# A change to a kernel

A Trainium2 kernel in raw Bass. Each change is traced through the code before it is run; then its result is given, and at the end why.

## The inputs

The reference program's inputs, by name, type and shape:

~~~text
x: float32 [4, 512, 512]
ctx_2048: float32 [4, 512, 512]
mask_BxS2_bk0: bool [4, 512]
L0_attn_in_proj_w: float32 [2320, 512]
L0_attn_out_proj_w: float32 [512, 1024]
L0_attn_D: float32 [16]
L0_attn_dt_bias: float32 [16]
L0_attn_A_log: float32 [16]
L0_attn_bnorm_w: float32 [128]
L0_attn_cnorm_w: float32 [128]
L0_attn_ln_w: float32 [512]
L0_attn_ln_b: float32 [512]
L0_ffn_W_r: float32 [512, 1]
L0_ffn_b_r: float32 [1]
L0_ffn_W1: float32 [512, 2048]
L0_ffn_b1: float32 [2048]
L0_ffn_W2: float32 [2048, 512]
L0_ffn_b2: float32 [512]
L0_ffn_position_ids: int32 [4, 1024]
L0_ffn_cache_position: int32 [1024]
L1_attn_weight_qkv: float32 [768, 512]
L1_attn_weight_proj: float32 [512, 512]
L1_ffn_w1: float32 [1408, 512]
L1_ffn_w2: float32 [512, 1408]
L1_ffn_w3: float32 [1408, 512]
~~~

## The kernel

This version passes the check below. Parts that the changes do not touch are left out, as marked.

~~~python
from contextlib import ExitStack
import numpy as np
import concourse.bass as bass
from concourse import mybir
F32 = mybir.dt.float32
F32R = mybir.dt.float32r
BF16 = mybir.dt.bfloat16
F8 = mybir.dt.float8e4
U32 = mybir.dt.uint32
U8 = mybir.dt.uint8
U16 = mybir.dt.uint16
ALU = mybir.AluOpType
# ... lines 13 to 16 left out
BATCH, SEQ, D = 4, 512, 512
NT = BATCH * SEQ // P
TPB = SEQ // P
# ... lines 20 to 25 left out
FIRST_TURNS, LAST_TURN = 3, NT - 1
# ... lines 27 to 35 left out
ASCALE = float(AHD) ** -0.5
HID = 1408
KH = HID // P
ABS, QUARTERS = 8, 4
MAGIC = 1.5 * 2.0 ** 23
FP8_MAX = 448.0
HANDED_ON = {"squared": ("bc_squared", NT), "d_mean": ("bc_turned", NT), "e_mean": ("bcT_ready", NT),
             "f_mean": ("pair_done", NT), "e_centred": ("cb_ready", NT), "e_back": ("xs_ready", 2 * NT), "f_centred": ("sums_done", NT),
             "f_scale": ("ex_ready", NT), "f_rounded": ("y_skip", NT), "h_scale": ("x_scaled", NT),
             "oT_lo": ("z_ready", 2 * NT), "wproj_hi": ("yT_hi", 2 * NT), "wproj_lo": ("yT_lo", 2 * NT),
             "h_rounded": ("out_done", NT), "h_gain": ("bc_scaled", NT), "v_ready": ("y_done", 2 * NT),
             "q_step": ("y_gated", 2 * NT), "v_mean": ("y_added", 2 * NT),
             "tops_made": ("z_tanh", 2 * NT), "limits_made": ("dt_log", 3 * NT), "limits_turned": ("bc_rms", 2 * NT),
             "scale_step": ("cum_done", NT), "weighed": ("cum_kept", NT), "picked": ("neg_cum", NT),
# ... lines 50 to 57 stand in the diff
    def __init__(self, engine, sig):
        self.engine, self.sig, self.seen = engine, sig, {}
    def wait_ge(self, name, count):
        if self.seen.get(name, 0) < count:
            self.engine.wait_ge(self.sig(name), count + HANDED_ON.get(name, (name, 0))[1])
            self.seen[name] = count
class Steps:
    def __init__(self):
        self.n = 0
    def next(self):
        self.n += 1
        return self.n
class Banks:
    def __init__(self, banks, held):
# ... lines 72 to 80 left out
        long, after = self.held[key[0]]
# ... lines 82 to 103 left out
def decoder_kernel(nc, x_in, ctx_in, ctxT_in, mask_in, win_in, wout_in, d_in, dtb_in, alog_in, bw_in, cw_in,
                   lnw_in, lnb_in, wr_in, br_in, w1_in, b1_in, w2_in, b2_in, wqkv_in, wproj_in,
                   f1_in, f2_in, f3_in, out):
    with ExitStack() as top:
        signals = {}
        def sig(name):
            name = HANDED_ON.get(name, (name, 0))[0]
            if name not in signals:
                signals[name] = top.enter_context(nc.semaphore(name))
            return signals[name]
        banks = Banks([top.enter_context(nc.psum_tensor(f"bank{i}", [P, 512], F32)) for i in range(8)], {
            "un": (0.5, 4.5), "proj0": (1.5, 7), "proj_x": (2.8, 2), "proj_z": (2.8, 3), "bcT": (0.3, 2.5),
            "sums": (0.6, 2), "cum": (0.3, 2), "pair": (0.3, 2), "off": (0.9, 3), "y": (1.8, 3), "state": (0.9, 3),
            "yT": (0.5, 7.5), "out": (5.5, 2), "u": (0.5, 2.5), "scores": (3.5, 3), "p": (0.5, 3), "read": (2.6, 3),
# ... lines 118 to 141 left out
        un_planes = Region(nc, lo_start, ph.at).ring("un_planes", 2, [P, 2, D], U16)
# ... lines 143 to 147 left out
        un_rows = nc.dram_tensor("un_rows", (NT, P, 2, D), U16)
        y_rows = nc.dram_tensor("y_rows", (NT, 2, P, 2, 512), U16)
# ... lines 150 to 181 left out
        def y_planes(k, n):
            return planes_in(zs[k % 2][:, n * 512:(n + 1) * 512])
        def turned_halves(ap):
            return ap.bitcast(U16).rearrange("p (k r) -> p k r", r=2 * P)
        def turned_y(k, n):
            return banks.of["yT", k, n][:] if k == LAST_TURN else y[k % 2][:, n * 512:(n + 1) * 512]
# ... lines 188 to 242 left out
        before = ph.one("before", [P, P])
# ... lines 244 to 335 left out
        for n in range(NT):
# ... lines 337 to 341 left out
            o_whole.append((("o_begun", n + 1), ("o_added", ADDS[n] + 1), ("o_added", ADDS[n] + 2), last)[s])
            pv_added += [("o_added", ADDS[n] + 1), ("o_added", ADDS[n] + 2), last][:s]
# ... lines 344 to 350 left out
        def tensor_program(e):
# ... lines 352 to 372 left out
            def project(i, n):
# ... lines 374 to 382 left out
                product(bank[:, 0:b - a], [pair for k in range(KD) for pair in thrice(
                    hi[:, k, :], lo[:, k, :], win_hi[:, k, a:b], win_lo[:, k, a:b])]).then_inc(sig("projected"), 1)
            def turn_bc(m):
                bank = banks.claim(w, ("bcT", m), "bcT_ready", m + 1)
                w.wait_ge("bc_scaled", m + 1)
                for n in range(2):
                    made = e.transpose(bank[:, n * P:(n + 1) * P], bc_half(m, n)[:], ident[:])
                made.then_inc(sig("bc_turned"), 1)
            def sums(m):
                bank = banks.claim(w, ("sums", m), "ex_ready", m + 1)
                w.wait_ge("consts", 8)
                w.wait_ge("dt_step", 4 * m + 4)
                logs = dt[m % 2][:, 2, :]
                for n in sums_of(m):
                    made = e.matmul(bank[:, n * NH:(n + 1) * NH], (upto, beyond)[n][:], logs, start=True, stop=True)
                made.then_inc(sig("sums_done"), 1)
# ... lines 399 to 403 left out
            def pair(m):
                bank = banks.claim(w, ("pair", m), "cb_ready", m + 1)
                if m == 1:
                    keep_busy(bank, 8)
                w.wait_ge("bcT_ready", m + 1)
                e.matmul(bank[:, 0:P], cb[:], cT[:], start=True, stop=True).then_inc(sig("pair_done"), 1)
            def off_product(m, n):
                if m % TPB == 0:
                    return
                oi, _ = order_of(m)
                bank = banks.claim(w, ("off", m, n), "off_scaled", 2 * oi + n + 1)
                w.wait_ge("bcT_ready", m + 1)
                w.wait_ge("state_ready", 2 * oi + 2)
                e.matmul(bank[:], cT[:], state[:, n * 512:(n + 1) * 512], start=True, stop=True).then_inc(
                    sig("off_done"), 1)
            def y_product(m, n):
                bank = banks.claim(w, ("y", m, n), "y_added", 2 * m + n + 1)
                w.wait_ge("xs_ready", 2 * m + 2)
                for j in range(NH // 2):
                    h = n * NH // 2 + j
                    w.wait_ge("w_ready", NG * m + h // HG + 1)
                    made = e.matmul(bank[:, j * HD:(j + 1) * HD], wgt[h // HG][:, h % HG, :],
                                    xs[m % 2][:, h * HD:(h + 1) * HD], start=True, stop=True)
                made.then_inc(sig("y_done"), 1)
            def state_product(m):
                if m % TPB == TPB - 1:
                    return
                _, si = order_of(m)
                for n in range(2):
                    bank = banks.claim(w, ("state", m, n), "state_ready", 2 * si + n + 1)
                    w.wait_ge("xs_weighted", si + 1)
                    e.matmul(bank[:], bs[m % 2][:], xs[m % 2][:, n * 512:(n + 1) * 512],
                             start=True, stop=True).then_inc(sig("state_done"), 1)
            def turn_y(k, n):
                bank = banks.claim(w, ("yT", k, n), "yT_lo", 2 * k + n + 1)
                w.wait_ge("y_gated", 2 * k + n + 1)
                turn(bank, y[k % 2][:, n * 512:(n + 1) * 512], 4, ident).then_inc(sig("y_turned"), 1)
            def mix_out(k):
# ... lines 442 to 444 left out
                product(bank[:], [pair for c in range(DI // P) for pair in thrice(
                    yT_hi[:, c * P:(c + 1) * P], yT_lo[:, c * P:(c + 1) * P], wout_hi[:, c, :],
                    wout_lo[:, c, :])]).then_inc(sig("out_done"), 1)
            def turn_u(i):
                bank = banks.claim(w, ("u", i), "uT_hi", NT + i + 1)
                w.wait_ge("u_ready", NT + i + 1)
                turn(bank, b_u[i % 2], KD, ident).then_inc(sig("u_turned"), 1)
            def scores(i):
                b = i // TPB
                bank = banks.claim(w, ("scores", i), "masked", i + 1)
                w.wait_ge("uT_hi", NT + i + 1)
                w.wait_ge(f"ctxT_loaded_{b}", 16)
                uT = b_uT[i % 2]
                product(bank[:], [(uT[:, k * P:(k + 1) * P], wq[:, b, k, :]) for k in range(KD)]).then_inc(
                    sig("scored"), 1)
            turn_un(0)
            project(0, 0)
            project(0, 1)
            project(0, 2)
            project(0, 3)
            running(0)
            sums(0)
            turn_un(1)
            project(0, 4)
# ... lines 469 to 514 stand in the diff
                bank = banks.claim(w, ("p", i), "pT_lo", i + 1)
                w.wait_ge("exped", i + 1)
                turn(bank, sc[i % 3], TPB, ident).then_inc(sig("p_turned"), 1)
            def recall(i):
                b = i // TPB
                bank = banks.claim(w, ("read", i), "x_recalled", i + 1)
                if i in (6, 10, 14):
                    keep_busy(bank, 6)
                w.wait_ge("pT_lo", i + 1)
                for k in range(TPB):
                    w.wait_ge("ctx_lo", 2 * b + k // 2 + 1)
                    cols = slice(k * P, (k + 1) * P)
                    made = product(bank[:], thrice(pT_hi[i % 2][:, cols], pT_lo[:, cols], ctx_hi[:, k, :],
# ... lines 528 to 616 left out
            scores(1)
            turn_p(0)
            turn_limits(0)
            scores(2)
            spread_tops(0)
            turn_p(1)
            for n in range(3, NT + 7):
# ... lines 624 to 631 left out
                if t1 is not None and t1 > 2:
                    scores(t1)
# ... lines 634 to 643 left out
                if t0 is not None:
                    turn_u(t0)
# ... lines 646 to 711 left out
            def turn_o(n):
                bank = banks.claim(w, ("o", n), "oT_lo", n + 1)
                w.wait_ge(*o_whole[n])
                turn(bank, o[n % 2], KD, ident).then_inc(sig("o_turned"), 1)
# ... lines 716 to 732 left out
            def e_product(n):
# ... lines 734 to 737 left out
                product(bank[:], [(eT[:, k * P:(k + 1) * P], wq[:, i // TPB, k, :]) for k in range(KD)]).then_inc(
                    sig("crossed"), 1)
# ... lines 740 to 744 left out
            def turn_last_h(p):
# ... lines 746 to 748 left out
                turn(bank, f_h[(NT - 1) % 2][:, a:b], (b - a) // P, ident).then_inc(sig("o_turned"), 1)
            def f_up(n):
                for p, (a, b) in enumerate(parts):
# ... lines 752 to 757 left out
                    product(bank[:, 0:b - a], [(fqT[n % 6][:, k * P:(k + 1) * P], f3[:, k, a:b]) for k in range(KD)]
                            ).then_inc(sig("h_done"), 1)
# ... lines 760 to 800 left out
        def vector_program(e):
            w, own = Waits(e, sig), Steps()
            def a_stats(g):
# ... lines 804 to 815 left out
            def normal(i):
                b, c = divmod(i, TPB)
                w.wait_ge("stat_step", stats_by(group_of(i)))
                if i:
                    w.wait_ge("uT_lo", i)
                e.tensor_scalar(un[:], x[i][:], a_mv[b % 2][:, c, 0:1], a_rs[b % 2][:, 2, c:c + 1],
                                ALU.subtract, ALU.mult).then_inc(sig("u_ready"), 1)
            def scale_un(i):
                bank = un if i >= FIRST_TURNS else banks.of["un", i]
                w.wait_ge("ln_loaded", 32)
                if i >= FIRST_TURNS:
                    w.wait_ge("un_back", 16 * (i - FIRST_TURNS + 1))
# ... lines 828 to 833 left out
            def low_uT(i):
                w.wait_ge("uT_hi", i + 1)
                e.tensor_tensor(a_uT_lo[i % 2][:].rearrange("p k n -> p (k n)"), un[:],
                                a_uT_hi[i % 2][:].bitcast(F32).rearrange("p k n -> p (k n)"),
                                ALU.subtract).then_inc(sig("uT_lo"), 1)
            def low_piece(n):
                w.wait_ge("win_hi", n + 1)
                hi, lo, _, _ = todo[n]
                e.tensor_tensor(lo, piece_view(n), hi.bitcast(F32), ALU.subtract).then_inc(sig("win_lo"), 1)
            def dt_raw(i):
                bank = banks.of["proj0", i, 0]
                w.wait_ge("x_first", 48)
                w.wait_ge("bc_squared", i + 1)
                if i:
                    w.wait_ge("dt_step", 4 * i)
                e.tensor_tensor(dt[i % 2][:, 0, :], bank[:, 2 * DS:2 * DS + NH], dtb[:], ALU.add).then_inc(
                    sig("dt_step"), 1)
            def scale_bc(i):
                bank = banks.of["proj0", i, 0]
                w.wait_ge("bc_rms", 2 * i + 2)
                for n in range(2):
                    made = e.tensor_scalar(bc_half(i, n)[:], bank[:, n * DS:(n + 1) * DS],
                                           sq[i % 2][:, 2 + n:3 + n], None, ALU.mult)
                made.then_inc(sig("bc_scaled"), 1)
            def turned_bc(m):
# ... lines 859 to 867 left out
            def mask_pair(m):
                w.wait_ge("consts", 8)
                w.wait_ge("pair_done", m + 1)
                e.tensor_tensor(cb[:], banks.of["pair", m][:, 0:P], upto[:], ALU.mult).then_inc(sig("cb_ready"), 1)
            def clamp_decay(m, q):
                w.wait_ge("neg_cum", m + 1)
                w.wait_ge("cum_spread", 16 * (m + 1))
                if m:
                    w.wait_ge("y_done", 2 * (m - 1) + q // 2 + 1)
                for j in range(HG):
                    h = q * HG + j
                    made = e.tensor_scalar(wgt[q][:, j, :], cum_all[:, h, :], neg[m % 2][:, h:h + 1], 0.0, ALU.add, ALU.min)
                made.then_inc(sig("clamped"), 1)
            def weigh_pair(m, q):
                G = NG * m + q
                w.wait_ge("decay_exp", G + 1)
                w.wait_ge("cb_ready", m + 1)
                e.tensor_tensor(wgt[q][:], wgt[q][:], cb[:].unsqueeze(1).broadcast_to([P, HG, P]), ALU.mult).then_inc(
                    sig("w_ready"), 1)
            def scale_off(m, n):
# ... lines 888 to 910 left out
            def gate_z(i, n):
                part = zs[i % 2][:, n * 512:(n + 1) * 512]
                w.wait_ge("z_tanh", 2 * i + n + 1)
                e.scalar_tensor_tensor(out=part, in0=part, scalar=1.0, in1=banks.of["proj_z", i, 3 + n][:],
                                       op0=ALU.add, op1=ALU.mult).then_inc(sig("z_ready"), 1)
# ... lines 916 to 924 left out
            def add_state(m):
# ... lines 926 to 939 left out
            def low_yT(k, n):
                cols = slice(n * 512, (n + 1) * 512)
                w.wait_ge("yT_hi", 2 * k + n + 1)
                e.tensor_tensor(yT_lo[:, cols], turned_y(k, n), yT_hi[:, cols].bitcast(F32),
                                ALU.subtract).then_inc(sig("yT_lo"), 1)
# ... lines 945 to 957 left out
            a_stats(0)
            normal(0)
            scale_un(0)
            low_piece(0)
            low_uT(0)
            low_piece(1)
            low_piece(2)
            a_stats(1)
            dt_raw(0)
            low_piece(3)
            normal(1)
            low_piece(4)
            scale_bc(0)
            scale_un(1)
            gate_z(0, 0)
            low_uT(1)
            gate_z(0, 1)
            w.wait_ge("small_loaded", 48)
            e.tensor_tensor(bcw[:], bw[:], cw[:], ALU.mult).then_inc(sig("mixer_consts"), 1)
            normal(2)
            turned_bc(0)
            clamp_decay(0, 0)
            clamp_decay(0, 1)
# ... lines 981 to 1052 stand in the diff
                    add_state(m)
            dotted = []
            def to_fp8(val, tmp, done, n):
                if n:
                    w.wait_ge(done, n)
                e.tensor_scalar(tmp.bitcast(U32), val.bitcast(U32), 0x7F800000, None, ALU.bitwise_and).then_inc(
                    sig("vector_step"), 1)
                w.wait_ge("vector_step", own.next())
                e.tensor_scalar(tmp, tmp, 2.0 ** -6, 1.5 * 2.0 ** 20, ALU.max, ALU.mult).then_inc(
                    sig("vector_step"), 1)
                w.wait_ge("vector_step", own.next())
                e.tensor_tensor(val, val, tmp, ALU.add).then_inc(sig("vector_step"), 1)
                w.wait_ge("vector_step", own.next())
                e.tensor_tensor(val, val, tmp, ALU.subtract).then_inc(sig(done), 1)
            def mask_scores(i):
# ... lines 1068 to 1072 left out
                e.tensor_tensor_reduce(sc[i % 3][:], banks.of["scores", i][:], hidden[b][:], 1.0, -3e38, ALU.add,
# ... lines 1074 to 1357 left out
            def attend_add(n, t):
# ... lines 1359 to 1362 left out
                else:
                    w.wait_ge("o_added", ADDS[n] + 1)
                w.wait_ge("pv_ready", PVS[n] + t)
                e.tensor_tensor(o[n % 2][:], o[n % 2][:], pv[(PVS[n] + t - 1) % 2][:], ALU.add).then_inc(
                    sig("o_added"), 1)
# ... lines 1368 to 1415 left out
            def f_gate(n, p):
                a, b = parts[p]
                w.wait_ge("g_ready", 3 * n + p + 1)
                w.wait_ge("h_done", 3 * n + p + 1)
# ... lines 1420 to 1434 left out
            def last_quantise():
                a, b = parts[1]
                w.wait_ge("o_turned", NT + 2)
# ... lines 1438 to 1459 left out
            for n in range(NT + 15):
# ... lines 1461 to 1500 left out
                if t5 is not None:
                    add_to_x(t5, "e", "crossed", d_mv[2][t5 % 2], "f", "x_crossed")
# ... lines 1503 to 1518 left out
        def scalar_program(e):
            w = Waits(e, sig)
            def high_piece(n):
                w.wait_ge(f"land_{lands[n]}", 16 * (rounds[n] + 1))
                e.activation(todo[n][0], piece_view(n), ACT.Copy).then_inc(sig("win_hi"), 1)
            def scale_x(i):
                b, c = divmod(i, TPB)
                w.wait_ge("stat_step", more_by(group_of(i)))
                w.wait_ge("u_ready", i + 1)
                e.activation(x[i][:], x[i][:], ACT.Identity, bias=a_rs[b % 2][:, 4, c:c + 1],
                             scale=a_rs[b % 2][:, 3, c:c + 1]).then_inc(sig("x_scaled"), 1)
            def split_un(i):
                if i < FIRST_TURNS:
                    return
# ... lines 1533 to 1542 stand in the diff
                    w.wait_ge("projected", 5 * (i - 1))
                e.activation(a_uT_hi[i % 2][:].rearrange("p k n -> p (k n)"), un[:], ACT.Copy).then_inc(sig("uT_hi"), 1)
            def square_bc(i):
                bank = banks.of["proj0", i, 0]
                w.wait_ge("projected", 5 * i + 1)
                if i:
                    w.wait_ge("bc_turned", i)
                if i >= 2:
                    w.wait_ge("state_done", 2 * state_count(i - 2))
                for n in range(2):
                    made = e.activation(bc_half(i, n)[:], bank[:, n * DS:(n + 1) * DS], ACT.Square,
                                        accum_out=sq[i % 2][:, n:n + 1])
                made.then_inc(sig("bc_squared"), 1)
# ... lines 1556 to 1558 left out
                e.activation(lg, raw, ACT.Abs).then_inc(sig("dt_log"), 1)
                w.wait_ge("dt_log", 3 * i + 1)
                e.activation(lg, lg, ACT.Exp, scale=-1.0).then_inc(sig("dt_log"), 1)
                w.wait_ge("dt_log", 3 * i + 2)
                e.activation(lg, lg, ACT.Ln, bias=1.0).then_inc(sig("dt_log"), 1)
            def keep_xs(i, n):
                w.wait_ge("projected", 5 * i + 2 + n)
                if i >= 2:
                    w.wait_ge("y_done", 2 * (i - 2) + 2)
                    w.wait_ge("y_skip", i - 1)
                    w.wait_ge("state_done", 2 * state_count(i - 2))
                e.activation(xs[i % 2][:, n * 512:(n + 1) * 512], banks.of["proj_x", i, 1 + n][:], ACT.Copy).then_inc(
                    sig("xs_ready"), 1)
# ... lines 1572 to 1578 stand in the diff
                w.wait_ge("sums_done", m + 1)
                if m >= 2:
                    w.wait_ge("off_scaled", 2 * off_count(m - 2))
                    w.wait_ge("xs_weighted", state_count(m - 2))
                if m >= 2:
                    w.wait_ge("clamped", NG * (m - 1))
                e.activation(neg[m % 2][:], banks.of["sums", m][:, 0:NH], ACT.Copy, scale=-1.0).then_inc(
                    sig("neg_cum"), 1)
                cols = slice(0, (sums_of(m)[-1] + 1) * NH)
                e.activation(ex[m % 2][:].rearrange("p a h -> p (a h)")[:, cols], banks.of["sums", m][:, cols],
                             ACT.Exp).then_inc(sig("ex_ready"), 1)
            def keep_cum(i):
                w.wait_ge("cum_done", i + 1)
# ... lines 1592 to 1594 left out
            def exp_decay(m, q):
                G = NG * m + q
                w.wait_ge("clamped", G + 1)
                flat = wgt[q][:].rearrange("p a b -> p (a b)")
                e.activation(flat, flat, ACT.Exp).then_inc(sig("decay_exp"), 1)
            def high_yT(k, n):
                if k == LAST_TURN:
# ... lines 1602 to 1619 left out
            def square_u(i):
                square_rows(i, "u", b_mv[i % 2])
            def square_v(i):
                square_rows(i, "v", c_mv[i % 2])
            def normal_u(i):
                mv = b_mv[i % 2]
                w.wait_ge("u_rstd", 3 * i + 3)
                if i >= 2:
                    w.wait_ge("u_turned", FIRST_TURNS + i - 1)
                e.activation(b_u[i % 2][:], x[i][:], ACT.Identity, bias=mv[:, 4:5], scale=mv[:, 3:4]).then_inc(
                    sig("u_ready"), 1)
            def keep_uT(i):
                w.wait_ge("u_turned", FIRST_TURNS + i + 1)
                if i >= 2:
                    w.wait_ge("scored", i - 1)
                e.activation(b_uT[i % 2][:], banks.of["u", i][:], ACT.Copy).then_inc(sig("uT_hi"), 1)
            high_piece(0)
            high_uT(0)
            high_piece(1)
            square_bc(0)
            high_piece(2)
            high_piece(3)
            w.wait_ge("x_first", 48)
            e.activation(nega[:], nega[:], ACT.Exp).then_inc(sig("nega_exp"), 1)
            log_dt(0)
            high_piece(4)
            keep_xs(0, 0)
            keep_xs(0, 1)
            keep_cum(0)
            exp_sums(0)
            tanh_z(0, 0)
            high_uT(1)
            tanh_z(0, 1)
            scale_x(0)
            scale_x(1)
# ... lines 1655 to 1710 stand in the diff
                if c == 0 and b >= 2:
                    w.wait_ge("route_turn", 4 * b - 5)
                e.activation(u3[b % 2][:, c, :], x[i][:], ACT.Identity, bias=route[b][:, 0, c:c + 1],
                             scale=route[b][:, 1, c:c + 1]).then_inc(sig("v_ready"), 1)
            def exp_scores(i):
                s = sm[i % 3]
                w.wait_ge("bias_ready", i + 1)
                e.activation(sc[i % 3][:], sc[i % 3][:], ACT.Exp, bias=s[:, 1:2], scale=SCALE,
                             accum_out=s[:, 3:4]).then_inc(sig("exped"), 1)
            def keep_pT(i):
                w.wait_ge("p_turned", i + 1)
                if i >= 2:
                    w.wait_ge("recalled", i - 1)
# ... lines 1724 to 1778 left out
            for n in range(NT + 7):
# ... lines 1780 to 1782 left out
                if t0 is not None and t0 > 3:
                    square_u(t0)
# ... lines 1785 to 1790 left out
                if t1 is not None and t1 > 2:
                    keep_uT(t1)
                if n == 2:
# ... lines 1794 to 1798 left out
                    square_u(3)
# ... lines 1800 to 1861 left out
            def high_du(n):
                w.wait_ge("u_turned", NT + FIRST_TURNS + n + 1)
# ... lines 1864 to 1877 left out
            def high_oT(n):
                w.wait_ge("o_turned", n + 1)
                w.wait_ge("attended", n)
                e.activation(oT_hi[:], banks.of["o", n][:], ACT.Copy).then_inc(sig("oT_ready"), 1)
            def keep_eT(n):
                w.wait_ge("eu_turned", n + 1)
                w.wait_ge("crossed", n)
# ... lines 1885 to 1897 left out
            def d_normal(n):
                w.wait_ge("d_rstd", 3 * n + 3)
                if n:
                    w.wait_ge("u_turned", NT + FIRST_TURNS + n)
# ... lines 1902 to 1940 left out
            def f_quantise(n):
                w.wait_ge("f_rounded", n + 1)
                w.wait_ge("x_routed", NT)
                if n == NT - 1:
                    w.wait_ge("u_turned", 2 * NT + FIRST_TURNS + 1)
                    w.wait_ge("h_done", 3 * n - 15)
# ... lines 1947 to 1956 left out
            def h_quantise(n):
                if n == NT - 1:
                    w.wait_ge("f_done", NT - 2)
                    for p in (0, 2):
                        a, b = parts[p]
                        w.wait_ge("o_turned", NT + p + 1)
# ... lines 1963 to 2015 left out
        def gpsimd_program(e):
# ... lines 2017 to 2027 left out
            def stats(g):
# ... lines 2029 to 2037 left out
            def more_stats(g):
# ... lines 2039 to 2049 left out
            def root_bc(i):
                s = sq[i % 2]
                w.wait_ge("bc_squared", i + 1)
                e.tensor_scalar(s[:, 0:2], s[:, 0:2], 1.0 / DS, EPS, ALU.mult, ALU.add).then_inc(sig("bc_rms"), 1)
                w.wait_ge("bc_rms", 2 * i + 1)
                e.tensor_tensor(s[:, 2:4], s[:, 0:2], mhalf[:, 0:2], ALU.pow).then_inc(sig("bc_rms"), 1)
# ... lines 2056 to 2091 left out
            def weigh_xs(m):
                if m % TPB == TPB - 1:
                    return
                w.wait_ge("y_skip", m + 1)
                w.wait_ge("ex_ready", m + 1)
                w.wait_ge("y_done", 2 * m + 2)
                e.tensor_tensor(by_head(xs[m % 2][:]), by_head(xs[m % 2][:]), heads(ex[m % 2][:, 1, :], 0, NH),
                                ALU.mult).then_inc(sig("xs_weighted"), 1)
# ... lines 2100 to 2113 left out
            def mean_u(i):
                row_mean(i, "u", "x_mixed", b_sum[:, i:i + 1], b_mv[i % 2])
            def mean_v(i):
                row_mean(i, "v", "x_recalled", c_mv[i % 2][:, 0:1], c_mv[i % 2])
            def deviation_u(i):
                mv = b_mv[i % 2]
                row_deviation(i, "u", mv, mv[:, 3:4], mv[:, 4:5], "u_ready")
# ... lines 2121 to 2123 left out
            def hide_masked(n):
# ... lines 2125 to 2130 left out
                e.tensor_scalar(hidden[b][:], masks[b][:], -1.0, 1e30, ALU.add, ALU.mult).then_inc(
                    sig("hidden"), 1)
            diagonal(ident[:], 0.0, ALU.not_equal, -1, 1, 1.0, "consts", 0)
            e.memset(ones[:], 1.0).then_inc(sig("consts"), 1)
            e.memset(mhalf[:], -0.5).then_inc(sig("consts"), 1)
            diagonal(upto[:], 1.0, ALU.is_ge, 1, -1, 0.0, "consts", 4)
            diagonal(beyond[:], 1.0, ALU.is_gt, -1, 1, 0.0, "consts", 6)
            w.wait_ge("consts", 8)
            stats(0)
            stats(1)
            root_bc(0)
            decay_logs(0)
            more_stats(0)
            more_stats(1)
# ... lines 2145 to 2182 stand in the diff
                    return
                shift, scale, acc = (route[b][:, k, :] for k in (0, 1, 5))
                w.wait_ge("picked", b + 1)
                w.wait_ge("route_turn", 4 * b + 2)
                w.wait_ge("v_ready", TPB * b + TPB)
                e.tensor_scalar(acc, selected(b), -1.0, 1.0, ALU.mult, ALU.add).then_inc(sig("kept_ready"), 1)
                w.wait_ge("kept_ready", 4 * b + 1)
                e.tensor_tensor(scale, scale, acc, ALU.mult).then_inc(sig("kept_ready"), 1)
                e.tensor_tensor(shift, shift, acc, ALU.mult).then_inc(sig("kept_ready"), 1)
                w.wait_ge("kept_ready", 4 * b + 3)
                e.tensor_scalar(scale, scale, 1.0, 1.0, ALU.add, ALU.mult).then_inc(sig("kept_ready"), 1)
            def by_block(b, n, scale):
                part = wq[:, b].rearrange("p k n -> p (k n)")[:, n * 2 * SEQ:(n + 1) * 2 * SEQ]
                return part.rearrange("p (g n) -> p g n", n=P), bscale[:, b, scale, n * 2 * KD:(n + 1) * 2 * KD] \
# ... lines 2197 to 2223 left out
            for n in range(NT + 7):
# ... lines 2225 to 2229 left out
                if t2 is not None and t2 > 0:
                    hide_masked(t2)
# ... lines 2232 to 2235 left out
                if t0 is not None and t0 > 2:
                    mean_u(t0)
# ... lines 2238 to 2241 left out
                if t1 is not None and t1 > 2:
                    deviation_u(t1)
# ... lines 2244 to 2269 left out
            def attend_begin(n):
                w.wait_ge("at_step", 6 * n + 6)
                if n >= 2:
                    w.wait_ge("o_turned", n - 1)
# ... lines 2274 to 2284 left out
            def attend_last(n):
# ... lines 2286 to 2288 left out
                w.wait_ge("o_added", ADDS[n] + 2)
# ... lines 2290 to 2367 left out
        def sync_program(e):
            w = Waits(e, sig)
            def load_x(b):
                for i in range(max(1, b * TPB), (b + 1) * TPB):
                    e.dma_start(x[i][:], x_in[i]).then_inc(sig(f"x_loaded_{b}"), 16)
            def load_piece(n):
                if rounds[n]:
                    w.wait_ge("win_lo", lands[:n].index(lands[n]) + 1)
                e.dma_start(piece_view(n), todo[n][2]).then_inc(sig(f"land_{lands[n]}"), 16)
            def spread_cum(i):
                w.wait_ge("cum_kept", i + 1)
                e.dma_start(cum_rows.ap()[i].rearrange("(h n) -> h n", n=P), cum[:]).then_inc(sig("cum_out"), 16)
                w.wait_ge("cum_out", 16 * (i + 1))
                if i:
                    w.wait_ge("clamped", NG * i)
                else:
                    w.wait_ge("win_lo", 1)
                e.dma_start(cum_all[:].rearrange("p h n -> p (h n)"), cum_rows.ap()[i:i + 1, :].broadcast_to(
                    [P, NH * P])).then_inc(sig("cum_spread"), 16)
# ... lines 2387 to 2401 stand in the diff
                if b < in_win:
                    w.wait_ge("projected", len(cuts) * NT)
                else:
                    w.wait_ge("x_mixed", NT)
                if b == BATCH - 1:
                    w.wait_ge("ctx_lo", 2)
                e.dma_start(wq[:, b], ctxT_in[b]).then_inc(sig(f"ctxT_loaded_{b}"), 16)
                if b:
                    w.wait_ge("x_mixed", NT)
                if b >= 2:
                    w.wait_ge("hidden", b - 1)
                e.dma_start(masks[b][:], mask_in[b:b + 1, :].broadcast_to([P, SEQ])).then_inc(
                    sig(f"mask_loaded_{b % 2}"), 16)
# ... lines 2415 to 2437 left out
            load_x(0)
            load_piece(3)
            w.wait_ge("x_first", 16)
            for dst, src in ((dtb, dtb_in), (nega, alog_in)):
                e.dma_start(dst[:], src.broadcast_to([P, NH])).then_inc(sig("x_first"), 16)
            load_piece(4)
            e.dma_start(dvec[:], d_in.broadcast_to([P, NH])).then_inc(sig("small_loaded"), 16)
            for dst, src in ((bw, bw_in), (cw, cw_in)):
                e.dma_start(dst[:], src).then_inc(sig("small_loaded"), 16)
            load_piece(5)
            load_piece(6)
            spread_cum(0)
            load_x(1)
            for i in range(1, NT + 2):
                m, k = i - 1, i - 2
# ... lines 2453 to 2465 stand in the diff
            e.dma_start(wr[:], wr_in.broadcast_to([P, D])).then_inc(sig("small_loaded"), 16)
            e.dma_start(br[:], br_in.broadcast_to([P, 1])).then_inc(sig("small_loaded"), 16)
            load_memory(1)
            e.dma_start(b1[:], b1_in).then_inc(sig("small_loaded"), 16)
            e.dma_start(b2[:], b2_in.broadcast_to([P, D])).then_inc(sig("small_loaded"), 16)
            for f in range(WCHUNKS):
                load_chunk(f)
            load_stage(0, 0)
            load_stage(0, 1)
            load_memory(2)
            load_memory(3)
            for f in range(WCHUNKS, KF):
                load_chunk(f)
# ... lines 2479 to 2489 left out
            def turn_fq(n):
                w.wait_ge("fq_ready", n + 1)
                if n >= 6:
                    w.wait_ge("h_done", 3 * n - 15)
# ... lines 2494 to 2563 left out
~~~

## The check

Each version is built for the chip and then run in the instruction-level simulator with its race detector on. The run must end, and the outputs must be finite and agree with the reference within bounds. A version can fail by a data race, a semaphore race, a deadlock, NaN or inf, wrong values, a read of memory that it has not written, or a refusal by the build. The simulator fills memory that was never written with NaN and refuses most reads of bytes that still belong to an earlier tile. The race detector takes semaphore waits and drains, with what follows from them, as order. Queue order serves between TensorE's matmuls and transposes, except in the row-tile case below; on another engine it does not order a compute instruction's write after an earlier compute instruction's read, whatever the distance. It also counts as data races, when nothing orders them, two engines on one PSUM bank and 32-partition quadrant, reads included; two matmuls from different row tiles of one tiling mode into one bank and quadrant; and two Pool instructions in which different Q7 cores both read or both write the same 16 partitions, the cores being counted from each operand's start partition. A wait on an engine's compute instruction covers its earlier compute instructions. Most reads of SBUF or PSUM bytes last written under another tensor's name are refused, padding included.

## Change 1, to the kernel above

~~~diff
--- before.py
+++ after.py
@@ -50,8 +50,8 @@
              "pT_lo": ("decay_exp", 4 * NT), "ctx_lo": ("w_ready", 4 * NT), "early_h": ("xs_weighted", 3 * BATCH),
              "e_scales": ("un_split", NT - FIRST_TURNS), "at_step": ("y_split", 2 * LAST_TURN),
              "qkv_done": ("un_out", 16 * (NT - FIRST_TURNS)), "qkv_ready": ("un_back", 16 * (NT - FIRST_TURNS)),
-             "crossed": ("y_out", 32 * LAST_TURN), "h_done": ("y_back_0", 16 * LAST_TURN),
-             "o_turned": ("y_back_1", 16 * LAST_TURN)}
+             "crossed": ("y_out_0", 16 * LAST_TURN), "h_done": ("y_back_0", 16 * LAST_TURN),
+             "o_turned": ("y_back_1", 16 * LAST_TURN), "o_added": ("y_out_1", 16 * LAST_TURN)}
 def behind(n, lags):
     return [n - lag if 0 <= n - lag < NT else None for lag in range(lags)]
 class Waits:
@@ -469,46 +469,47 @@
             for i in range(1, NT + 2):
                 m, k = i - 1, i - 2
                 new, mix, old = i < NT, m < NT, 0 <= k
+                if mix:
+                    turn_bc(m)
+                if k == LAST_TURN:
+                    turn_y(k, 0)
+                if i == 2:
+                    state_product(0)
                 if new:
                     project(i, 0)
-                if i == 2:
-                    state_product(0)
                 if mix:
-                    turn_bc(m)
+                    pair(m)
+                if k == LAST_TURN:
+                    turn_y(k, 1)
+                if new:
+                    project(i, 1)
                 if i + 1 < FIRST_TURNS:
                     turn_un(i + 1)
-                if k == LAST_TURN:
-                    turn_y(k, 0)
-                if mix:
-                    pair(m)
                 if new:
-                    project(i, 1)
                     project(i, 2)
                 if mix:
                     off_product(m, 0)
+                    off_product(m, 1)
                 if new:
+                    sums(i)
                     running(i)
-                    sums(i)
-                if k == LAST_TURN:
-                    turn_y(k, 1)
+                    project(i, 3)
                 if mix:
                     y_product(m, 0)
-                if new:
-                    project(i, 3)
+                if i == NT + 1:
+                    scores(0)
+                if i == NT:
+                    turn_u(0)
+                if mix:
+                    y_product(m, 1)
                 if new:
                     project(i, 4)
-                if mix:
-                    off_product(m, 1)
-                    y_product(m, 1)
+                if i == NT + 1:
+                    turn_u(2)
                 if i == NT:
-                    turn_u(0)
-                if i == NT + 1:
-                    scores(0)
-                    turn_u(2)
+                    turn_u(1)
                 if old:
                     mix_out(k)
-                if i == NT:
-                    turn_u(1)
                 if mix and m > 0:
                     state_product(m)
             def turn_p(i):
@@ -981,72 +982,77 @@
             for i in range(1, NT + 2):
                 m, k = i - 1, i - 2
                 new, mix, old = i < NT, m < NT, 0 <= k
+                if mix and i > 1:
+                    turned_bc(m)
                 if 2 < i < NT - 1:
                     normal(i + 1)
-                if mix and i > 1:
-                    turned_bc(m)
+                if i == 2:
+                    add_state(0)
+                if i == 1:
+                    mask_pair(0)
+                if i == 2:
+                    low_piece(6)
                 if mix:
                     clamp_decay(m, 2)
+                if i == NT:
+                    add_state(m - 1)
+                if mix and i > 1:
+                    mask_pair(m)
+                if new:
+                    dt_raw(i)
+                if mix:
                     clamp_decay(m, 3)
                 if i == 2:
-                    add_state(0)
-                if i == 2:
-                    low_piece(6)
+                    a_stats(2)
+                if new:
+                    scale_bc(i)
+                if i == 1:
+                    weigh_pair(0, 0)
+                    weigh_pair(0, 1)
+                if mix and i > 1:
+                    weigh_pair(m, 0)
+                if i + 1 < NT:
+                    scale_un(i + 1)
                 if i == NT:
-                    add_state(m - 1)
                     add_mixed(k - 1)
                 if i == 1:
-                    mask_pair(0)
-                    weigh_pair(0, 0)
-                    weigh_pair(0, 1)
-                if new:
-                    dt_raw(i)
-                    scale_bc(i)
+                    low_piece(5)
                 if mix and i > 1:
-                    mask_pair(m)
-                if i + 1 < NT:
-                    scale_un(i + 1)
-                if mix and i > 1:
-                    weigh_pair(m, 0)
                     weigh_pair(m, 1)
-                if i == 2:
-                    a_stats(2)
-                if i == 1:
-                    low_piece(5)
-                if old:
-                    low_yT(k, 0)
-                if mix:
-                    scale_off(m, 0)
-                if i + 1 < NT:
-                    low_uT(i + 1)
                 if mix:
                     weigh_pair(m, 2)
+                if mix and new:
+                    weigh_pair(m, 3)
                 if i == NT:
                     weigh_pair(m, 3)
                 if mix:
+                    scale_off(m, 0)
+                if old:
+                    low_yT(k, 0)
+                    low_yT(k, 1)
+                if mix:
                     gate_y(m, 0)
-                if new:
-                    gate_z(i, 0)
-                if mix and new:
-                    weigh_pair(m, 3)
-                if old:
-                    low_yT(k, 1)
+                    scale_off(m, 1)
+                if i + 1 < NT:
+                    low_uT(i + 1)
+                if i == 1:
+                    normal(3)
                 if i > 1 and i + 3 < NT and (i + 3) % TPB == 0:
                     a_stats((i + 3) // TPB + 1)
                 if new:
-                    gate_z(i, 1)
-                if i == 1:
-                    normal(3)
-                if mix:
-                    scale_off(m, 1)
+                    gate_z(i, 0)
                 if mix:
                     gate_y(m, 1)
+                if new:
+                    clamp_decay(i, 0)
+                if mix:
                     decay_state(m)
                 if new:
-                    clamp_decay(i, 0)
                     clamp_decay(i, 1)
                 if i == NT + 1:
                     memory_limits(0)
+                if new:
+                    gate_z(i, 1)
                 if old and i != NT - 1:
                     add_mixed(k)
                 if mix and i not in (1, NT - 1):
@@ -1533,10 +1539,14 @@
                 w.wait_ge("u_ready", i + 1)
                 w.wait_ge("projected", 5 * (i - 1))
                 e.activation(un_planes[i % 2][:], halves_of(un[:]), ACT.Copy).then_inc(sig("un_split"), 1)
+                w.wait_ge("un_split", i - FIRST_TURNS + 1)
+                e.dma_start(un_rows.ap()[i], un_planes[i % 2][:]).then_inc(sig("un_out"), 16)
             def split_y(k, n):
                 w.wait_ge("y_gated", 2 * k + n + 1)
                 e.activation(y_planes(k, n), halves_of(y[k % 2][:, n * 512:(n + 1) * 512]), ACT.Copy).then_inc(
                     sig("y_split"), 1)
+                w.wait_ge("y_split", 2 * k + n + 1)
+                e.dma_start(y_rows.ap()[k, n], y_planes(k, n)).then_inc(sig(f"y_out_{n}"), 16)
             def high_uT(i):
                 w.wait_ge("un_scaled", i + 1)
                 if i >= 2:
@@ -1572,7 +1582,8 @@
             def tanh_z(i, n):
                 w.wait_ge("projected", 5 * i + 4 + n)
                 if i >= 2:
-                    w.wait_ge("y_out", 32 * (i - 1))
+                    w.wait_ge("y_out_0", 16 * (i - 1))
+                    w.wait_ge("y_out_1", 16 * (i - 1))
                 e.activation(zs[i % 2][:, n * 512:(n + 1) * 512], banks.of["proj_z", i, 3 + n][:], ACT.Tanh,
                              scale=0.5).then_inc(sig("z_tanh"), 1)
             def exp_sums(m):
@@ -1655,56 +1666,63 @@
             for i in range(1, NT + 2):
                 m, k = i - 1, i - 2
                 new, mix, old = i < NT, m < NT, 0 <= k
-                if i + 1 < NT:
-                    split_un(i + 1)
-                if i + 1 < NT:
-                    scale_x(i + 1)
                 if i == 1:
                     high_piece(5)
                 if mix:
                     exp_decay(m, 0)
+                if i + 1 < NT:
+                    split_un(i + 1)
+                if new:
+                    square_bc(i)
                 if mix:
                     exp_decay(m, 1)
                 if new:
-                    square_bc(i)
-                if mix:
-                    exp_decay(m, 2)
-                    exp_decay(m, 3)
-                if new:
                     log_dt(i)
-                if i == 1:
-                    high_piece(6)
-                if i + 1 < NT:
-                    high_uT(i + 1)
-                if new:
-                    keep_xs(i, 0)
-                    keep_xs(i, 1)
                 if old:
                     high_yT(k, 0)
                 if new:
+                    keep_xs(i, 0)
+                if i + 1 < NT:
+                    scale_x(i + 1)
+                if mix:
+                    exp_decay(m, 2)
+                if old:
+                    high_yT(k, 1)
+                if new:
                     keep_cum(i)
-                    exp_sums(i)
-                    tanh_z(i, 0)
                 if i == NT:
                     square_u(0)
+                if i == 1:
+                    high_piece(6)
+                if new:
+                    keep_xs(i, 1)
+                if mix:
+                    exp_decay(m, 3)
+                if i == NT:
                     square_u(1)
-                if old:
-                    high_yT(k, 1)
+                if i + 1 < NT:
+                    high_uT(i + 1)
                 if i == NT:
                     normal_u(0)
+                    keep_uT(0)
+                if new:
+                    tanh_z(i, 0)
+                    exp_sums(i)
+                if i == NT:
                     normal_u(1)
-                    square_u(2)
-                    keep_uT(0)
+                if m < LAST_TURN:
+                    split_y(m, 0)
                 if i == NT + 1:
-                    keep_uT(1)
                     normal_u(2)
-                    keep_uT(2)
                 if new:
                     tanh_z(i, 1)
                 if m < LAST_TURN:
-                    split_y(m, 0)
-                if m < LAST_TURN:
                     split_y(m, 1)
+                if i == NT + 1:
+                    keep_uT(1)
+                    keep_uT(2)
+                if i == NT:
+                    square_u(2)
             def normal_v(i):
                 b, c = divmod(i, TPB)
                 w.wait_ge("v_rstd", 3 * i + 3)
@@ -2145,38 +2163,40 @@
             for i in range(1, NT + 2):
                 m = i - 1
                 new, mix = i < NT, m < NT
-                if new:
-                    root_bc(i)
+                if i > 2 and i + 2 < NT and (i + 2) % TPB == 0:
+                    stats((i + 2) // TPB + 1)
+                if i == NT:
+                    mean_u(0)
                 if mix and i > 1:
                     skip_y(m)
                 if new:
+                    root_bc(i)
                     decay_logs(i)
                 if i == 1:
                     skip_y(m)
-                if i > 2 and i + 2 < NT and (i + 2) % TPB == 0:
-                    stats((i + 2) // TPB + 1)
-                    more_stats((i + 2) // TPB + 1)
                 if i == NT:
+                    deviation_u(0)
                     w.wait_ge("projected", len(cuts) * NT)
-                    mean_u(0)
                     mean_u(1)
-                    hide_masked(0)
+                    deviation_u(1)
                 if mix:
                     add_off(m, 0)
-                if i == 2:
-                    stats(2)
-                    more_stats(2)
                 if i == NT:
-                    deviation_u(0)
-                    deviation_u(1)
-                    mean_u(2)
+                    hide_masked(0)
                 if mix:
                     whole_decay(m)
                     add_off(m, 1)
+                    weigh_xs(m)
+                if i == NT:
+                    mean_u(2)
+                if i == 2:
+                    stats(2)
+                if i > 2 and i + 2 < NT and (i + 2) % TPB == 0:
+                    more_stats((i + 2) // TPB + 1)
+                if i == 2:
+                    more_stats(2)
                 if i == NT:
                     deviation_u(2)
-                if mix:
-                    weigh_xs(m)
             def keep_factors(n):
                 b, c = divmod(n, TPB)
                 if c < TPB - 1:
@@ -2387,15 +2407,11 @@
             def turn_un(i):
                 if i < FIRST_TURNS:
                     return
-                w.wait_ge("un_split", i - FIRST_TURNS + 1)
-                e.dma_start(un_rows.ap()[i], un_planes[i % 2][:]).then_inc(sig("un_out"), 16)
                 w.wait_ge("un_out", 16 * (i - FIRST_TURNS + 1))
                 e.dma_start_transpose(turned_halves(un[:]), un_rows.ap()[i].rearrange("p t d -> (p t) d")).then_inc(
                     sig("un_back"), 16)
             def turn_y(k, n):
-                w.wait_ge("y_split", 2 * k + n + 1)
-                e.dma_start(y_rows.ap()[k, n], y_planes(k, n)).then_inc(sig("y_out"), 16)
-                w.wait_ge("y_out", 16 * (2 * k + n + 1))
+                w.wait_ge(f"y_out_{n}", 16 * (k + 1))
                 e.dma_start_transpose(turned_halves(y[k % 2][:, n * 512:(n + 1) * 512]),
                                       y_rows.ap()[k, n].rearrange("p t d -> (p t) d")).then_inc(sig(f"y_back_{n}"), 16)
             def load_memory(b):
@@ -2453,13 +2469,12 @@
                 new, mix, old = i < NT, m < NT, 0 <= k
                 if i + 1 < NT:
                     turn_un(i + 1)
+                if i < BATCH - 1:
+                    load_x(i + 1)
+                if new:
+                    spread_cum(i)
                 if m < LAST_TURN:
                     turn_y(m, 0)
-                if new:
-                    spread_cum(i)
-                if i < BATCH - 1:
-                    load_x(i + 1)
-                if m < LAST_TURN:
                     turn_y(m, 1)
             load_memory(0)
             w.wait_ge("x_mixed", NT)
~~~

### Trace

1. Diff, in order.
- HANDED_ON: `y_out` becomes `y_out_0` (hosts `crossed`, offset 240) and `y_out_1` (hosts `o_added`, offset 240).
- TensorE loop: claims and products reordered; both `off_product` calls adjacent, `sums` before `running`, `project(i,3)` before `y_product(m,0)`.
- VectorE loop: `weigh_pair`, `low_yT`, `low_uT`, `gate_z`, `clamp_decay`, `mask_pair`, `add_mixed(k-1)` moved.
- `split_un`, `split_y`: ScalarE now issues the stores to `un_rows` and `y_rows`.
- `tanh_z`: two waits in place of one.
- ScalarE loop reordered.
- Pool loop: `mean_u(0)` and `deviation_u(0)` precede the `projected` wait; stats and `weigh_xs` moved.
- Sync: `turn_un` and `turn_y` keep only the transposes; `spread_cum` goes ahead of `turn_y(m,0)`.

2. Counts of the handed-on semaphores. `split_y(m, n)` runs for m = 0..14, so each `y_out_n` receives 15 × 16 = 240, which equals `16 * LAST_TURN`. The last old waits are `turn_y(14, n)` at 240. The first `o_added` wait asks 241, and the first addition is in the attention phase, which descends from the mixer output that consumed those transposes. No printed line still names `y_out`. The semaphore total is unchanged: one added, `o_added`'s own removed.

3. Can two stores in flight share `y_out_0`, so that a wait is met by a mixture? The Trainium skill (DMA: Bandwidth & Descriptors) warns of exactly that. Trip i = 1: `split_y(0,0)` issues the first. Trip 2: `tanh_z(2,0)` waits `y_out_0 >= 16` and `y_out_1 >= 16` before `split_y(1,0)`. Trip 15: 224 on both before `split_y(14,0)`. Each semaphore therefore has one store in flight. The split by n is what allows `split_y(k,1)` beside `split_y(k,0)`.

4. The same for `un_out`. `split_un(4)` waits `u_ready >= 5`; `normal(4)` waits `uT_lo >= 4`; `low_uT(3)` needs `uT_hi`, then `scale_un(3)`, which waits `un_back >= 16`, issued after `un_out >= 16`. One store in flight; `un_planes` reuse is covered by the same chain.

5. Sync lost its waits on `un_split` and `y_split`. Does the transpose overwrite `un` or `y` while ScalarE reads it? ScalarE waits on `un_split` (or `y_split`) before its `dma_start`, and sync waits for that store's full 16. Activation read, store, transpose are in a chain. The planes stored are also complete, since the wait is on the activation itself. Transposes are still issued from SP alone, so only one crossbar stream exists. A plain copy on the ACT queue is legal.

6. `zs` reuse: `tanh_z(i,n)` writes `zs[i%2]`, which holds the planes of turn i-2. Sixteen times (i-1) on both semaphores means stores 0..i-2 have landed. `y_planes(m,0)` is written after `y_gated`, when that half of z has been used.

7. Deadlock, first trip. TensorE: turn_bc(0), project(1,0), pair(0), project(1,1), turn_un(2), project(1,2), sums(1), running(1), project(1,3), y_product(0,0). `sums(1)` waits `dt_step >= 8`: `dt_raw(1)` needs `bc_squared 2` from `square_bc(1)`, which needs `projected 6`. All stand earlier. `y_product(0,0)` needs `w_ready 2`: `weigh_pair(0,1)` follows `exp_decay(0,1)`, just after `square_bc(1)`. `y_product(0,1)` needs `exp_decay(0,3)`, after `keep_cum(1)` and `keep_xs(1,1)`, both fed by products already issued.

8. Middle trip i = 8. VectorE `weigh_pair(7,3)` now precedes `scale_off(7,0)`; it needs `exp_decay(7,3)`, after `keep_cum(8)`, which needs `running(8)`. `running(8)` follows both off products and does not itself read off results. Banks then live: off 2, sums, cum, proj_x 2, at most 6 of 8, and `keep_xs` frees two without waiting for the weights. `clamp_decay(8,0)` needs `neg_cum 9`; `exp_sums(8)` follows `tanh_z(8,0)`, fed by project(8,3). `split_y(7,0)` needs `gate_y(7,0)`, earlier on VectorE. Sync: `turn_un(9)`, `spread_cum(8)` wanting `clamped 32` from `clamp_decay(7,3)`, then `turn_y`. No circle. How `Banks.claim` picks is left out.

9. Last trips. i = 16: turn_u(0) needs `normal_u(0)`, behind `deviation_u(0)`, behind `square_u(0)`; all before `keep_uT(0)`. `add_state(14)` precedes the off products' `scale_off`, and `off_product(15)` waits `state_ready` for it. i = 17: `scores(0)` needs `keep_uT(0)`, done in trip 16. `normal_u(2)` waits `deviation_u(2)`, which follows `square_u(2)` at the end of trip 16.

10. Writes after reads on VectorE. `turned_bc(m)` may overwrite `cb` read by `weigh_pair(m-1, 3)`. The next `clamp_decay(m,2)` stands after it, but `clamp_decay(m,1)` and the gating of turn m-1 stand before. Full `y_done` of m-1 implies all four `w_ready`; the waits within `gate_y` and `turned_bc` are left out. Their relative position to the weights is kept.

11. Pool, i = 16: `mean_u(0)` formerly ran after `projected >= 80`, now before it. Does `b_mv[0]` lie over `win`, still read by `project(15,4)`? Pool's known TensorE progress there is `y_done 30`, which precedes project(15,4) on TensorE, so nothing printed orders the two. The placement of `b_mv` and the body of `row_mean` are left out. `b_sum[:, i]` appears as the mean's source and is fed by the mixer additions, so it likely lies outside `win`. `deviation_u(0)` presumably awaits ScalarE's square, after `tanh_z(15,1)` with `projected 80`. This stays open, with no printed line proving an overlap.

12. Pool statistics: group 2 has `a_stats(2)` at i = 2, `stats(2)`, `more_stats(2)` in the same trip, before `normal(4)` and `scale_x(4)` at i = 3. Group order is kept.

13. Weighing: the new stores and split semaphores close by the two `tanh_z` waits, the riskiest new access being the ScalarE-issued store of `y_planes`. The remaining risk is the early `mean_u(0)`, a possible race if its buffer shares bytes with `win`. The forecast is a pass, with a data race as the main alternative.

Verdict before the run: it passes the check (chance of passing: 58 in 100).

### Result

The version passed the check. It also gave the right result on a Trainium2 chip.

## Why change 1 passed

A near version failed with a semaphore race:

~~~text
SemaphoreRace: Activation (I-8798) increments semaphore 177:y_out from 16 to 32 and is not ordered after SP (I-12532)'s wait for it >= 16, which can be met by Activation (I-8792) (incremented it to 16) and also by this update: on hardware the wait may pass after either.
~~~

From that version to this one:

~~~diff
--- before.py
+++ after.py
@@ -51,6 +51,6 @@
              "e_scales": ("un_split", NT - FIRST_TURNS), "at_step": ("y_split", 2 * LAST_TURN),
              "qkv_done": ("un_out", 16 * (NT - FIRST_TURNS)), "qkv_ready": ("un_back", 16 * (NT - FIRST_TURNS)),
-             "crossed": ("y_out", 32 * LAST_TURN), "h_done": ("y_back_0", 16 * LAST_TURN),
-             "o_turned": ("y_back_1", 16 * LAST_TURN)}
+             "crossed": ("y_out_0", 16 * LAST_TURN), "h_done": ("y_back_0", 16 * LAST_TURN),
+             "o_turned": ("y_back_1", 16 * LAST_TURN), "o_added": ("y_out_1", 16 * LAST_TURN)}
 def behind(n, lags):
     return [n - lag if 0 <= n - lag < NT else None for lag in range(lags)]
@@ -1547,5 +1547,5 @@
                     sig("y_split"), 1)
                 w.wait_ge("y_split", 2 * k + n + 1)
-                e.dma_start(y_rows.ap()[k, n], y_planes(k, n)).then_inc(sig("y_out"), 16)
+                e.dma_start(y_rows.ap()[k, n], y_planes(k, n)).then_inc(sig(f"y_out_{n}"), 16)
             def high_uT(i):
                 w.wait_ge("un_scaled", i + 1)
@@ -1583,5 +1583,6 @@
                 w.wait_ge("projected", 5 * i + 4 + n)
                 if i >= 2:
-                    w.wait_ge("y_out", 32 * (i - 1))
+                    w.wait_ge("y_out_0", 16 * (i - 1))
+                    w.wait_ge("y_out_1", 16 * (i - 1))
                 e.activation(zs[i % 2][:, n * 512:(n + 1) * 512], banks.of["proj_z", i, 3 + n][:], ACT.Tanh,
                              scale=0.5).then_inc(sig("z_tanh"), 1)
@@ -2411,5 +2412,5 @@
                     sig("un_back"), 16)
             def turn_y(k, n):
-                w.wait_ge("y_out", 16 * (2 * k + n + 1))
+                w.wait_ge(f"y_out_{n}", 16 * (k + 1))
                 e.dma_start_transpose(turned_halves(y[k % 2][:, n * 512:(n + 1) * 512]),
                                       y_rows.ap()[k, n].rearrange("p t d -> (p t) d")).then_inc(sig(f"y_back_{n}"), 16)
~~~

The risk lies in moving the stores from SP to ScalarE. In the starting kernel SP issued one store, waited for `y_out`, and only then issued the next, so two never overlapped. After the change ScalarE issues the store of `split_y(m, 0)` and soon that of `split_y(m, 1)`, with no wait on the first store between them.

The near version kept one `y_out`. Its message names two Activation increments, 0 to 16 and 16 to 32, and SP's wait for 16. These are likely the stores of `split_y(0, 0)` and `split_y(0, 1)` and the wait in `turn_y(0, 0)`. That wait could be met with the first store unfinished, so the transpose could read stale `y_rows`.

Here `sig(f"y_out_{n}")` separates the halves. On one half, `w.wait_ge("y_out_0", 16 * (i - 1))` and its `y_out_1` twin in `tanh_z` hold ScalarE until earlier stores landed: 16 in trip 2 before `split_y(1, 0)`, 224 in trip 15 before `split_y(14, 0)`. SP's `16 * (k + 1)` therefore has one possible source. Each semaphore ends at 240, the offset `16 * LAST_TURN` given to `crossed` and `o_added`.

The deciding rule is in the message and in the Trainium skill (DMA: Bandwidth & Descriptors): in-flight DMAs sharing a semaphore can fill each other's count.

The trace in hindsight. The forecast was right. Step 3 decided it: one store in flight per semaphore, with the split by n allowing the two halves to overlap. Steps 4 to 6 close `un_out`, the order from plane to store to transpose, and `zs` reuse.

Step 8 is false in "at most 6 of 8": its list omits the `proj0` bank, which `scale_bc(8)` may still have to read, so seven can be live.

Step 10 is false in "relative position to the weights is kept": with `new`, `weigh_pair(m, 3)` stood after `gate_y(m, 0)` and now stands before it.

Steps 8, 9, 10 and 11 lean on left-out bodies. The pass shows no deadlock, and no race found from the early `mean_u(0)`; it does not show where `b_mv` lies.

To carry over. When DMA issue moves from a queue that waited after each transfer to one that issues several, check for every wait on their semaphores that each increment it does not count is ordered after the wait or after the increments it counts.
